# A change to a kernel

A Trainium2 kernel in raw Bass. Each change is traced through the code before it is run; then its result is given, and at the end why.

## The inputs

From the reference program:

~~~python
kernel_name = 'mk_flamingo_gated_d1_seqx_r8_ee8ec2'
~~~

The reference program's inputs, by name, type and shape:

~~~text
x: float32 [32, 128, 128]
ctx_1024: float32 [32, 128, 128]
g_xattn: float32 [1]
g_ffn: float32 [1]
L0_xattn_Wqkv: float32 [128, 384]
L0_xattn_bqkv: float32 [384]
L0_xattn_Wqkv_aux: float32 [128, 384]
L0_xattn_bqkv_aux: float32 [384]
L0_xattn_Wo: float32 [128, 128]
L0_xattn_bo: float32 [128]
L0_xattn_g: float32 [16]
L0_ffn_gate_w: float32 [64, 128]
L0_ffn_gate_bias: float32 [64]
L0_ffn_We_gate: float32 [64, 128, 64]
L0_ffn_We_up: float32 [64, 128, 64]
L0_ffn_We_down: float32 [64, 64, 128]
L0_ffn_Ws_gate: float32 [128, 64]
L0_ffn_Ws_up: float32 [128, 64]
L0_ffn_Ws_down: float32 [64, 128]
~~~

## The kernel

This version passes the check below. Parts that the changes do not touch are left out, as marked.

~~~python
from contextlib import ExitStack
import numpy as np
import concourse.bass as bass
from concourse import mybir
P = 128
NB = 32
NS = 8
NTOK = NB * P
SCALE = float(1.0 / np.sqrt(8.0))
MDIV = 16.0
# ... lines 11 to 20 stand in the diff
        self.h = handle
        self.n = 0
class Queue:
# ... lines 24 to 26 left out
    def wait(self, toks):
        for t in toks:
            if t is None:
                continue
            s, v = t
            if self.reached.get(id(s), 0) < v:
                self.reached[id(s)] = v
                self._w(s.h, v)
    def _w(self, h, v):
        self.q.append(lambda e: e.wait_ge(h, v))
    def put(self, fn, after=(), sig=None, by=1):
        self.wait(after)
# ... lines 39 to 43 left out
        self.q.append(lambda e: fn(e).then_inc(h, by))
# ... lines 45 to 48 left out
class Ops:
    def __init__(self):
        self.pe, self.act, self.dve, self.pool, self.sp = Queue(), Queue(), Queue(), Queue(), Queue()
    def mm(self, out, lhsT, rhs, start=True, stop=True, after=(), sig=None):
        return self.pe.put(lambda e: e.matmul(out, lhsT, rhs, start=start, stop=stop), after, sig)
    def tr(self, out, in_, ident, after=(), sig=None):
        return self.pe.put(lambda e: e.transpose(out, in_, ident), after, sig)
    def actf(self, out, in_, func, bias=0.0, scale=1.0, after=(), sig=None):
        return self.act.put(lambda e: e.activation(out, in_, func, bias=bias, scale=scale), after, sig)
    def acopy(self, out, in_, after=(), sig=None):
        return self.act.put(lambda e: e.copy(out, in_), after, sig)
    def copy(self, q, out, in_, after=(), sig=None):
        return q.put(lambda e: e.tensor_copy(out, in_), after, sig)
    def tt(self, q, out, a, b, op, after=(), sig=None):
        return q.put(lambda e: e.tensor_tensor(out, a, b, op), after, sig)
    def ts(self, q, out, a, s1, s2, op0, op1, after=(), sig=None):
        if s2 is None:
            return q.put(lambda e: e.tensor_scalar(out, a, s1, None, op0), after, sig)
        return q.put(lambda e: e.tensor_scalar(out, a, s1, s2, op0, op1), after, sig)
    def stt(self, out, a, s, b, op0, op1, after=(), sig=None):
        return self.dve.put(lambda e: e.scalar_tensor_tensor(out, a, s, b, op0, op1), after, sig)
    def red(self, out, in_, op, after=(), sig=None):
        return self.dve.put(lambda e: e.tensor_reduce(out, in_, AX_X, op), after, sig)
    def recip(self, out, in_, after=(), sig=None):
        return self.dve.put(lambda e: e.reciprocal(out, in_), after, sig)
    def memset(self, q, out, v, after=(), sig=None):
# ... lines 75 to 83 stand in the diff
        def sb(name, shape, dt=F32):
            return st.enter_context(nc.sbuf_tensor(name, shape, dt))
        def sem(name):
            return Sem(st.enter_context(nc.semaphore(name)))
        pe_w = sem("pe_w")
        pe_s = sem("pe_s")
        pe_st = sem("pe_st")
        pe_pv = sem("pe_pv")
        ac_w = sem("ac_w")
        ac_e = sem("ac_e")
        dv_w = sem("dv_w")
        dv_m = sem("dv_m")
        pl_w = sem("pl_w")
# ... lines 97 to 103 stand in the diff
        wOl = sb("wOl", [P, P], F16)
        wGh = sb("wGh", [P, 192], F16)
        wGl = sb("wGl", [P, 192], F16)
        wSh = sb("wSh", [64, P], F16)
        wSl = sb("wSl", [64, P], F16)
# ... lines 109 to 113 left out
        TBO = sb("TBO", [P, P])
        TT = sb("TT", [P, 2])
        G2 = sb("G2", [P, 16, 2])
        ones = sb("ones", [1, P])
        small = sb("small", [P, 32])
        ident = cst[:, 0:P]
        XS = [sb(f"XS{i}", [P, 4, P]) for i in range(4)]
        CX = [sb(f"CX{i}", [P, 512]) for i in range(2)]
        CT = [sb(f"CT{i}", [P, 2, 512], F16) for i in range(3)]
        XN = sb("XN", [P, 4, P])
        XT = [sb(f"XT{i}", [P, 2, 512], F16) for i in range(3)]
        F = [sb(f"F{i}", [P, 512]) for i in range(2)]
# ... lines 126 to 132 stand in the diff
        E = [sb(f"E{i}", [P, 512]) for i in range(5)]
        OP = [sb(f"OP{i}", [P, 512]) for i in range(2)]
        R = [sb(f"R{i}", [P, 16, 2]) for i in range(2)]
        RG = [sb(f"RG{i}", [P, 16, 2]) for i in range(2)]
        NR = [sb(f"NR{i}", [P, 16, 2, 8]) for i in range(2)]
# ... lines 138 to 143 stand in the diff
        mv1 = sb("mv1", [P, 4, 2])
        rs1 = sb("rs1", [P, 4])
        st2 = sb("st2", [P, 4, 6])
# ... lines 147 to 153 stand in the diff
        EX1 = sb("EX1", [P, 4, 64])
        SG = sb("SG", [P, 4, 64])
        SC = sb("SC", [P, 4, 64])
# ... lines 157 to 167 left out
        GR = sb("GR", [P, 4, 12])
        G8 = sb("G8", [P, 4, 8])
        PN = sb("PN", [P, 4, 8])
        MS = sb("MS", [P, 4, 64])
        M8 = sb("M8", [P, 4, 8])
        MR = sb("MR", [P, 4, 64])
# ... lines 174 to 180 stand in the diff
        s_w = sem("s_w")
        s_wst = [sem(f"s_wst{i}") for i in range(2)]
        o.dma(SP, wstage[:, 0:640], wA, sig=s_w)
# ... lines 184 to 189 stand in the diff
        s_x = [sem(f"s_x{i}") for i in range(4)]
        s_c = [sem(f"s_c{i}") for i in range(2)]
        x_in, c_in = {}, {}
        x_done, cx_done = {}, {}
        def load(s):
            x_in[s] = o.dma(SP, XS[s % 4][:, :, :], x[4 * s:4 * s + 4].rearrange("b t d -> t b d"),
                            after=[x_done.get(s - 4)], sig=s_x[s % 4])
            c_in[s] = o.dma(SP, CX[s % 2][:, :], ctxT[:, 512 * s:512 * s + 512],
                            after=[cx_done.get(s - 2)], sig=s_c[s % 2])
        load(0)
        load(1)
        wh = o.acopy(wAh[:, :], wstage[:, 0:640], after=[w_in], sig=ac_w)
        wl = o.tt(DV, wAl[:, :], wstage[:, 0:640], wAh[:, :], ALU.subtract, after=[w_in, wh], sig=dv_w)
        wA_ok = [wh, wl]
        woh = o.acopy(wOh[:, :], wstage[:, 640:768], sig=ac_w)
        wgh = o.acopy(wGh[:, :], wstage[:, 768:960], sig=ac_w)
        wol = o.tt(PL, wOl[:, :], wstage[:, 640:768], wOh[:, :], ALU.subtract, after=[w_in, woh], sig=pl_w)
        wgl = o.tt(PL, wGl[:, :], wstage[:, 768:960], wGh[:, :], ALU.subtract, after=[wgh], sig=pl_w)
        wO_ok, wG_ok = [woh, wol], [wgh, wgl]
        wsh = o.acopy(wSh[:, :], wstage[0:64, 960:1088], sig=ac_w)
        wsl = o.tt(PL, wSl[:, :], wstage[0:64, 960:1088], wSh[:, :], ALU.subtract, after=[wsh], sig=pl_w)
        wS_ok = [wsh, wsl]
        for i in range(2):
# ... lines 213 to 219 stand in the diff
            pad_z = o.memset(DV, QB[i][:, :, :, :], 0.0, sig=dv_w)
        on1 = o.memset(PL, ones[:, :], 1.0, sig=pl_w)
        gs_c = o.memset(PL, GS[:, :, 8:12], BIG, sig=pl_w)
        mh_c = o.memset(PL, mh[:, :], -0.5, sig=pl_w)
# ... lines 224 to 230 stand in the diff
        a1 = o.actf(TT[:, :], bcT[:, 208:210], ACT.Tanh, after=[bct], sig=ac_w)
        a2 = o.actf(small[:, 0:16], bcT[:, 192:208], ACT.Exp, scale=-1.0, after=[bct], sig=ac_w)
        a3 = o.actf(gcol[:, 0:1], colT[:, 5:6], ACT.Exp, scale=-1.0, after=[w_in], sig=ac_w)
        d = o.ts(DV, small[:, 0:16], small[:, 0:16], 1.0, None, ALU.add, None, after=[a2], sig=dv_w)
        d2 = o.ts(DV, gcol[:, 0:1], gcol[:, 0:1], 1.0, None, ALU.add, None, after=[a3], sig=dv_w)
        g1 = o.recip(G2[:, :, 1], small[:, 0:16], after=[d], sig=dv_w)
        d3 = o.recip(gcol[:, 1:2], gcol[:, 0:1], after=[d2], sig=dv_w)
        g_ok = o.ts(DV, G2[:, :, 0], G2[:, :, 1], -1.0, 1.0, ALU.mult, ALU.add, after=[g1], sig=dv_w)
        d4 = o.tt(DV, gcol[:, 2:3], colT[:, 4:5], colT[:, 3:4], ALU.subtract, after=[w_in], sig=dv_w)
# ... lines 240 to 244 left out
        tbo = o.ts(DV, TBO[:, :], psD[:, 0:P], TT[:, 0:1], None, ALU.mult, None, after=[t, a1], sig=dv_w)
        psD_free = [tbo]
        bias64 = bcT[:, 128:192]
        free = {"A": psD_free, "C": [], "V": []}
        pad_ok, xt_ok, ct_ok = {}, {}, {}
        s_pad = [sem(f"s_pad{i}") for i in range(2)]
        s_pada = [sem(f"s_pada{i}") for i in range(2)]
        last_st = {}
        last_s = {}
        last_v = {}
        hl_used = {}
# ... lines 256 to 265 left out
                def f():
                    st_["st", b] = o.dve.put(lambda e: e.bn_stats(st1[:, b, :], X[:, b, :]), [x_in[s], rs_done.get(s - 1)], dv_w)
                return f
            def aggr(b):
                def f():
                    st_["mv"] = o.dve.put(lambda e: e.bn_aggr(mv1[:, b, :], st1[:, b, :]), [st_["st", b]], dv_w)
# ... lines 272 to 276 left out
                def f():
                    t = o.ts(DV, XN[:, b, :], X[:, b, :], mv1[:, b, 0:1], rs1[:, b:b + 1], ALU.subtract, ALU.mult,
                             after=[st_["rs"], xtr_done.get(s - 1)], sig=dv_w)
                    st_["xn"] = xn_done[s] = rs_done[s] = t
# ... lines 281 to 287 left out
                def f():
                    for b in (2 * h, 2 * h + 1):
                        t = o.tr(psA[:, 128 * b:128 * b + 128], XN[:, b, :], ident,
                                 after=[st_["xn"], w_in] + free["A"], sig=pe_w)
                    st_["t"] = xtr_done[s] = t
# ... lines 293 to 301 left out
                def f():
                    w = wA_ok + (xt_ok[s] if k < 2 else ct_ok[s]) + free["A"]
                    o.mm(psA[:, :], wAh[:, c0:c0 + P], src[:, 0, :], stop=False, after=w)
                    o.mm(psA[:, :], wAh[:, c0:c0 + P], src[:, 1, :], start=False, stop=False)
# ... lines 306 to 339 left out
        rs_done, xn_done, xtr_done, f_free = {}, {}, {}, [None, None]
        smax = {}
        m_ok = {}
        nS = [0]
        s_m = [sem(f"s_m{i}") for i in range(2)]
# ... lines 345 to 404 left out
        e_free, op_free, op_ok, o_ok = {}, {}, {}, {}
# ... lines 406 to 420 left out
        def otail(b):
# ... lines 422 to 424 left out
                def f():
                    for i in (2 * k, 2 * k + 1):
                        t = o.tr(psC[:, 128 * i:128 * i + 128], OP[b % 2][:, 128 * i:128 * i + 128], ident,
                                 after=[op_ok[b]] + free["C"], sig=pe_w)
                    c["t"] = op_free[b] = t
# ... lines 430 to 443 left out
            def l():
                dst = O[s % 2][:, q, :].rearrange("p (h r) -> p h r", h=16)
                n4 = NR[b % 2]
                o_ok[b] = o.tt(DV, dst, n4[:, :, 0, :], n4[:, :, 1, :], ALU.add,
                               after=[c["n"], otr_done.get(s - 2)], sig=dv_w)
            return [(3, g(0)), (4, g(1)), (5, h), (6, k), (7, l)]
        c_rg, c_nr, otr_done = {}, {}, {}
        of_free, x2_done, xf_free, cw_ok, x1_ok, x2t_ok = [None], {}, [None], {}, {}, {}
        rt = {}
# ... lines 453 to 458 stand in the diff
            def otr(h):
                def f():
                    for b in (2 * h, 2 * h + 1):
                        t = o.tr(psD[:, 128 * b:128 * b + 128], O[s % 2][:, b, :], ident,
                                 after=[o_ok[4 * s + 3]] + free["A"], sig=pe_w)
                    c["t"] = otr_done[s] = t
                return f
            def ots():
                a, b, d = split(psD[:, :], OF[:, :], OT[:, 0, :], OT[:, 1, :], [c["t"], y_done.get(s - 1)], [of_free[0]])
# ... lines 468 to 486 left out
            def stats(b):
                def f():
                    c["st", b] = o.dve.put(lambda e: e.bn_stats(st2[:, b, :], X1[:, 4 * s + b, :]), [x1_ok[s]], dv_w)
                return f
            def aggr(b):
                def f():
                    c["mv"] = o.dve.put(lambda e: e.bn_aggr(mv2[:, b, :], st2[:, b, :]), [c["st", b]], dv_w)
                return f
            def rstd():
                t = o.ts(PL, rs2[:, :], mv2[:, :, 1], EPS, None, ALU.add, None, after=[c["mv"]], sig=pl_w)
# ... lines 497 to 509 stand in the diff
                a, b, d = split(psD[:, :], XF[:, :], X2T[:, s, 0, :], X2T[:, s, 1, :], [c["t"]], [xf_free[0]])
                free["A"] = [a]
                xf_free[0] = d
                x2t_ok[s] = [b, d]
            def logits():
                for b in range(4):
                    d = psD[:, 64 * b:64 * b + 64]
                    sl = slice(128 * b, 128 * b + 128)
# ... lines 518 to 530 left out
                def f():
                    c["sg"] = o.recip(SG[:, b, :], EX1[:, b, :], after=[c["e1"], rt.get("ws")], sig=dv_w)
                    rt["sg"] = c["sg"]
# ... lines 534 to 542 left out
                def f():
                    c[name] = o.tt(DV, out, a, b, op, after=[c[k] for k in after] + [rt.get("gs")], sig=dv_w)
# ... lines 545 to 560 left out
                def f():
                    c["g8", b] = o.dve.put(lambda e: e.max(G8[:, b, :], GS[:, b, :]), [c["gs"]], dv_w)
                return f
            def gmark(b):
                def f():
                    c["gr"] = o.dve.put(lambda e: e.match_replace(GR[:, b, :], G8[:, b, :], GS[:, b, :], -BIG),
                                        [c["g8", b]], dv_w)
                    rt["gr"] = c["gr"]
# ... lines 569 to 578 left out
                def f():
                    c["m8", b] = o.dve.put(lambda e: e.max(M8[:, b, :], MS[:, b, :]), [c["ms"]], dv_w)
                return f
            def emark(b):
                def f():
                    c["mr"] = o.dve.put(lambda e: e.match_replace(MR[:, b, :], M8[:, b, :], MS[:, b, :], -2.0 * BIG),
                                        [c["m8", b]], dv_w)
                return f
            def w1():
                c["ws"] = o.stt(WS[:, :, :].rearrange("p b c -> p (b c)"), MR[:, :, :].rearrange("p b c -> p (b c)"),
                                -2.0 * BIG, SG[:, :, :].rearrange("p b c -> p (b c)"), ALU.is_equal, ALU.mult,
                                after=[c["mr"]], sig=dv_w)
                rt["ws"] = c["ws"]
            def w2():
                c["sm"] = o.red(sm[:, :], WS[:, :, :], ALU.add, after=[c["ws"]], sig=dv_w)
            def w3():
# ... lines 595 to 603 stand in the diff
            plan += [(13 + b // 2, norm(b)) for b in b4] + [(15, xtr(0)), (16, xtr(1)), (17, xts)]
            plan += [(21, logits), (22, expl), (22, r1)] + [(24 + b, r2(b)) for b in b4] + [(28, r2b)]
# ... lines 606 to 646 stand in the diff
            bS, bT = slot // 8, slot // 8 - LAG
            if bS < NB:
                score(bS, g, a)
            if 0 <= bT < NB:
                tscore(bT, g, a)
            elif pvq:
                pv(*pvq.pop(0))
            while due.get(slot):
# ... lines 655 to 741 stand in the diff
                SP.play(e)
            @block.gpsimd
            def _(e):
                PL.play(e)
# ... lines 746 to 754 left out
def layout(inputs):
    I = {k: np.asarray(v) for k, v in inputs.items()}
# ... lines 757 to 760 left out
    W, Wa = I['L0_xattn_Wqkv'], I['L0_xattn_Wqkv_aux']
    b, ba = I['L0_xattn_bqkv'], I['L0_xattn_bqkv_aux']
    wA = np.concatenate([W[:, perm], W[:, 128 + perm], W[:, 256:384], Wa[:, 128 + perm], Wa[:, 256:384]], 1)
    gh = I['L0_xattn_g']
    z = np.zeros(128, np.float32)
    cols = np.stack([b[perm], b[128 + perm], ba[128 + perm], b[256:384], ba[256:384], np.repeat(gh, 8), z, z], 1)
# ... lines 767 to 781 stand in the diff
    from concourse.bass_utils import run_bass_kernel_spmd as _run
    laid = layout(inputs)
    nc = _bacc.Bacc("TRN2", target_bir_lowering=False, num_devices=1)
    arrays, args = {}, []
    for name in _ORDER:
        a = laid[name]
        arrays[f"in_{name}_dram"] = a
        args.append(nc.dram_tensor(f"in_{name}_dram", a.shape, _mybir.dt.from_np(a.dtype), kind="ExternalInput").ap())
    args.append(nc.dram_tensor("out_0_dram", (NB, P, P), F32, kind="ExternalOutput").ap())
# ... lines 791 to 793 left out
~~~

## The check

Each version is built for the chip and then run in the instruction-level simulator with its race detector on. The run must end, and the outputs must be finite and agree with the reference within bounds. A version can fail by a data race, a semaphore race, a deadlock, NaN or inf, wrong values, a read of memory that it has not written, or a refusal by the build. The simulator fills memory that was never written with NaN and refuses most reads of bytes that still belong to an earlier tile. The race detector takes semaphore waits and drains, with what follows from them, as order. Queue order serves between TensorE's matmuls and transposes, except in the row-tile case below; on another engine it does not order a compute instruction's write after an earlier compute instruction's read, whatever the distance. It also counts as data races, when nothing orders them, two engines on one PSUM bank and 32-partition quadrant, reads included; two matmuls from different row tiles of one tiling mode into one bank and quadrant; and two Pool instructions in which different Q7 cores both read or both write the same 16 partitions, the cores being counted from each operand's start partition. A wait on an engine's compute instruction covers its earlier compute instructions. Most reads of SBUF or PSUM bytes last written under another tensor's name are refused, padding included.

## Change 1, to the kernel above

~~~diff
--- before.py
+++ after.py
@@ -11,10 +11,19 @@
 EPS = 1e-5
 BIG = 1.0e30
 LAG = 2
+NG = 8
+REG = NTOK + P
+DUMMY = NG * REG
+NBLK = 4 * NTOK // P + NG - 1
+NDV = 12
+TABC = 32 + 2 * NBLK + 19 + 4 * NBLK + NG
+RW = P + NG * 9
 ALU = mybir.AluOpType
 ACT = mybir.ActivationFunctionType
 F32 = mybir.dt.float32
 F16 = mybir.dt.float16
+I32 = mybir.dt.int32
+U32 = mybir.dt.uint32
 AX_X = mybir.AxisListType.X
 class Sem:
     def __init__(self, handle):
@@ -75,9 +84,15 @@
         return q.put(lambda e: e.memset(out, v), after, sig)
     def dma(self, q, out, in_, after=(), sig=None):
         return q.put(lambda e: e.dma_start(out, in_), after, sig, by=16)
+    def scatter(self, dram, idx, src, op, after=(), sig=None):
+        return self.pool.put(lambda e: e.indirect_dma_start(dram, bass.IndirectOffsetOnAxis(idx, 0), src, None,
+                                                            compute_op=op), after, sig, by=16)
+    def reg(self, q, cell, src, lo, hi, after=()):
+        q.put(lambda e: cell.append(e.value_load(src, min_val=lo, max_val=hi)), after)
+        return cell
 def bc(ap, shape):
     return ap.to_broadcast(shape)
-def program(nc, x, ctxT, wA, wO, wG, wSd, cols, row, wEg, wEu, wEd, consts, out):
+def program(nc, x, ctxT, wA, wO, wG, wSd, cols, row, wEg, wEu, wEd, consts, c16, tokc, tabc, out):
     o = Ops()
     PE, AC, DV, PL, SP = o.pe, o.act, o.dve, o.pool, o.sp
     with ExitStack() as st:
@@ -97,7 +112,9 @@
         wstage = sb("wstage", [P, 640 + P + 192 + P])
         WG = sb("WG", [P, 2, 4096], F16)
         wst = [sb(f"wst{i}", [P, 512]) for i in range(2)]
-        cst = sb("cst", [P, P])
+        cst = sb("cst", [P, P + 32])
+        TRI = sb("TRI", [P, 2 * P + 1], F16)
+        TOK = sb("TOK", [P, NB + 1], U32)
         wAh = sb("wAh", [P, 640], F16)
         wAl = sb("wAl", [P, 640], F16)
         wOh = sb("wOh", [P, P], F16)
@@ -126,7 +143,6 @@
         HL = [sb(f"HL{i}", [P, 2, 512], F16) for i in range(3)]
         QB = [sb(f"QB{i}", [P, 4, 4, 512], F16) for i in range(2)]
         KP = [[sb(f"KP{i}_{a}", [P, 4, 512], F16) for a in range(2)] for i in range(2)]
-        mrow = sb("mrow", [1, 512], F16)
         M = [sb(f"M{i}", [P, 32]) for i in range(2)]
         mT = [sb(f"mT{i}", [32, P], F16) for i in range(2)]
         V = [sb(f"V{i}", [P, 16, 2, 32]) for i in range(2)]
@@ -138,6 +154,7 @@
         O = [sb(f"O{i}", [P, 4, P]) for i in range(2)]
         OF = sb("OF", [P, 512])
         OT = sb("OT", [P, 2, 512], F16)
+        mrow = OT[0:1, 0, :]
         XB = sb("XB", [P, 4, P])
         X1 = sb("X1", [P, NB, P])
         st1 = sb("st1", [P, 4, 6])
@@ -147,7 +164,16 @@
         mv2 = sb("mv2", [P, 4, 2])
         rs2 = sb("rs2", [P, 4])
         mh = sb("mh", [P, 4])
-        X2 = sb("X2", [P, 4, P])
+        ROW = [sb(f"ROW{i}", [P, 4, RW]) for i in range(3)]
+        TBC = wstage[0:NG, 0:TABC]
+        PAD = wstage[:, TABC:TABC + RW]
+        GM = [sb(f"GM{i}", [P, 4, 8], F16) for i in range(2)]
+        CU = [sb(f"CU{i}", [P, 4, 8], F16) for i in range(2)]
+        CUT = sb("CUT", [P, 8], F16)
+        KY = sb("KY", [P, 4, 8])
+        K8 = sb("K8", [P, 4, 8])
+        IX = [sb(f"IX{i}", [P, 4, 4], U32) for i in range(3)]
+        CWR = sb("CWR", [P, 8, 9])
         XF = sb("XF", [P, 512])
         X2T = sb("X2T", [P, NS, 2, 512], F16)
         EX = sb("EX", [P, 4, 64])
@@ -174,7 +200,8 @@
         WS = sb("WS", [P, 4, 64])
         sm = sb("sm", [P, 4])
         sr = sb("sr", [P, 4])
-        CW = sb("CW", [P, NB, 64])
+        XD = nc.dram_tensor("xd", (DUMMY + P, RW), F32).ap()
+        ACC = nc.dram_tensor("acc", (NTOK + P, P), F32).ap()
         ps = [st.enter_context(nc.psum_tensor(f"ps{i}", [P, 512], F32)) for i in range(8)]
         psS, psT, psO, psA, psC, psV = ps[0:2], ps[2:4], ps[4], ps[5], ps[6], ps[7]
         psD = psA
@@ -184,6 +211,8 @@
         o.dma(SP, wstage[:, 640:768], wO, sig=s_w)
         o.dma(SP, wstage[:, 768:960], wG, sig=s_w)
         o.dma(SP, cst[:, :], consts, sig=s_w)
+        o.dma(SP, TRI[:, :], c16, sig=s_w)
+        o.dma(SP, TOK[:, :], tokc, sig=s_w)
         o.dma(SP, colT[:, :], cols, sig=s_w)
         o.dma(SP, wstage[0:64, 960:1088], wSd, sig=s_w)
         w_in = o.dma(SP, rowT[:, :], row, sig=s_w)
@@ -213,7 +242,7 @@
             v_z = o.memset(PL, V[i][:, :, :, :], 0.0, sig=pl_w)
             v_z = o.memset(PL, V[i][:, :, 0, 8:9], 1.0, after=[v_z], sig=pl_w)
             v_z = o.memset(PL, V[i][:, :, 1, 17:18], 1.0, after=[v_z], sig=pl_w)
-        m_c = o.memset(PL, mrow[:, :], -MDIV, sig=pl_w)
+        m_c = o.memset(PL, mrow, -MDIV, sig=pl_w)
         for i in range(2):
             for a in range(2):
                 pad_z = o.memset(DV, KP[i][a][:, :, :], 0.0, sig=dv_w)
@@ -224,7 +253,7 @@
         s_mc = sem("s_mc")
         for i in range(2):
             for a in range(2):
-                m_const = o.dma(SP, KP[i][a][96 + a:97 + a, :, :], bc(mrow[:, :].unsqueeze(1), [1, 4, 512]),
+                m_const = o.dma(SP, KP[i][a][96 + a:97 + a, :, :], bc(mrow.unsqueeze(1), [1, 4, 512]),
                                 after=[m_c, pad_z], sig=s_mc)
         t = o.mm(psD[:, 0:210], ones[:, :], rowT[:, :], after=[w_in, on1], sig=pe_w)
         bct = o.copy(DV, bcT[:, :], psD[:, 0:210], after=[t], sig=dv_w)
@@ -453,6 +482,8 @@
         def tail(s):
             c = {}
             Xs = XS[s % 4]
+            row = ROW[s % 3]
+            cells = row[:, :, P:RW].rearrange("p b (g c) -> p b g c", g=8)
             def xb():
                 c["xb"] = o.tt(PL, XB[:, :, :], Xs[:, :, :], bc(TBO[:, :].unsqueeze(1), [P, 4, P]), ALU.add,
                                after=[x_in[s], tbo, x1_ok.get(s - 1)], sig=pl_w)
@@ -497,13 +528,13 @@
                 c["rs"] = o.tt(PL, rs2[:, :], rs2[:, :], mh[:, :], ALU.pow, after=[t], sig=pl_w)
             def norm(b):
                 def f():
-                    c["x2"] = o.ts(DV, X2[:, b, :], X1[:, 4 * s + b, :], mv2[:, b, 0:1], rs2[:, b:b + 1],
-                                   ALU.subtract, ALU.mult, after=[c["rs"], x2tr.get(s - 1)], sig=dv_w)
+                    c["x2"] = o.ts(DV, row[:, b, 0:P], X1[:, 4 * s + b, :], mv2[:, b, 0:1], rs2[:, b:b + 1],
+                                   ALU.subtract, ALU.mult, after=[c["rs"], x2tr.get(s - 3), sc_ok.get(s - 3)], sig=dv_w)
                 return f
             def xtr(h):
                 def f():
                     for b in (2 * h, 2 * h + 1):
-                        t = o.tr(psD[:, 128 * b:128 * b + 128], X2[:, b, :], ident, after=[c["x2"]] + free["A"], sig=pe_w)
+                        t = o.tr(psD[:, 128 * b:128 * b + 128], row[:, b, 0:P], ident, after=[c["x2"]] + free["A"], sig=pe_w)
                     c["t"] = x2tr[s] = t
                 return f
             def xts():
@@ -595,9 +626,54 @@
                 c["sm"] = o.ts(DV, sm[:, :], sm[:, :], 0.4, 0.4e-20, ALU.mult, ALU.add, after=[c["sm"]], sig=dv_w)
             def w4():
                 c["sr"] = o.recip(sr[:, :], sm[:, :], after=[c["sm"]], sig=dv_w)
+            def w4b():
+                c["sr"] = o.ts(DV, sr[:, :], sr[:, :], TT[:, 1:2], None, ALU.mult, None, after=[c["sr"], a1], sig=dv_w)
             def w5():
-                cw_ok[s] = o.tt(DV, CW[:, 4 * s:4 * s + 4, :], WS[:, :, :], bc(sr[:, :].unsqueeze(2), [P, 4, 64]), ALU.mult,
-                                after=[c["sr"]], sig=dv_w)
+                cw_ok[s] = o.tt(DV, cells[:, :, :, 0:8], WS[:, :, :].rearrange("p b (g i) -> p b g i", g=8),
+                                bc(sr[:, :].unsqueeze(2).unsqueeze(3), [P, 4, 8, 8]), ALU.mult,
+                                after=[c["sr"], sc_ok.get(s - 3)], sig=dv_w)
+            def dest():
+                t = TOK[:, 4 * s:4 * s + 4].unsqueeze(2).unsqueeze(3)
+                c["id"] = o.copy(PL, cells[:, :, :, 8:9].bitcast(U32), bc(t, [P, 4, 8, 1]), after=[w_in, sc_ok.get(s - 3)], sig=pl_w)
+            def picked():
+                c["gm"] = o.ts(DV, GM[s % 2][:, :, :], GR[:, :, 0:8], -BIG, None, ALU.is_equal, None,
+                               after=[c["gr"], pos_done.get(s - 2)], sig=dv_w)
+                rt["gm"] = c["gm"]
+            def cum(k):
+                def f():
+                    w = [c["gm"], pos_done.get(s - 2), rt.get("cu"), cu_z]
+                    if k == 0 and s > 0:
+                        a, b = CU[(s - 1) % 2][:, 3, :], GM[(s - 1) % 2][:, 3, :]
+                    elif k > 0:
+                        a, b = CU[s % 2][:, k - 1, :], GM[s % 2][:, k - 1, :]
+                    else:
+                        rt["cu"] = cu_z
+                        return
+                    rt["cu"] = o.tt(DV, CU[s % 2][:, k, :], a, b, ALU.add, after=w, sig=dv_w)
+                return f
+            def pos():
+                d = psV[:, 384:416]
+                o.mm(d, TRI[:, 0:P], GM[s % 2][:, :, :], stop=False, after=[c["gm"], rt["cu"], w_in] + free["V"])
+                c["po"] = pos_done[s] = o.mm(d, TRI[:, P:2 * P], CU[s % 2][:, :, :], start=False, sig=pe_w)
+            def key1():
+                c["ky"] = o.tt(DV, KY[:, :, :], psV[:, 384:416].rearrange("p (b g) -> p b g", b=4),
+                               cst[:, P:P + 32].rearrange("p (b g) -> p b g", b=4), ALU.add,
+                               after=[c["po"], rt.get("k8")], sig=dv_w)
+                free["V"] = free["V"] + [c["ky"]]
+            def key2():
+                c["ky"] = o.tt(DV, KY[:, :, :], KY[:, :, :], GM[s % 2][:, :, :], ALU.mult, after=[c["ky"]], sig=dv_w)
+            def kmax(b):
+                def f():
+                    c["k8"] = rt["k8"] = o.dve.put(lambda e: e.max(K8[:, b, :], KY[:, b, :]), [c["ky"], rt.get("ix")], dv_w)
+                return f
+            def index():
+                c["ix"] = rt["ix"] = o.ts(DV, IX[s % 3][:, :, :], K8[:, :, 0:4], -1.0, None, ALU.add, None,
+                                          after=[c["k8"], sc_ok.get(s - 3)], sig=dv_w)
+            def send(b, k):
+                def f():
+                    sc_ok[s] = o.scatter(XD, IX[s % 3][:, b, k:k + 1], row[:, b, :], ALU.bypass,
+                                         after=[c["ix"], cw_ok[s], c["id"], c["x2"]], sig=s_sc[s % 3])
+                return f
             b4 = range(4)
             plan = [(0, xb), (0, otr(0)), (1, otr(1)), (2, ots), (5, y(0)), (6, y(1)), (7, x1)]
             plan += [(8 + b // 2, stats(b)) for b in b4] + [(10, aggr(b)) for b in b4] + [(11, rstd)]
@@ -606,41 +682,100 @@
             plan += [(29 + i, d) for i, d in enumerate(duels)] + [(39, gsum)]
             plan += [(40 + b // 2, gmax(b)) for b in b4] + [(42 + b // 2, gmark(b)) for b in b4] + [(44, pen), (45, mask)]
             plan += [(46 + b // 2, emax(b)) for b in b4] + [(48 + b // 2, emark(b)) for b in b4]
-            return plan + [(50, w1), (51, w2), (52, w3), (53, w4), (54, w5)]
-        y_done, x2tr = {}, {}
+            plan += [(45, picked), (45, dest)] + [(46 + k // 2, cum(k)) for k in b4] + [(50, pos), (51, key1), (52, key2)]
+            plan += [(50, w1), (51, w2), (52, w3), (53, w4), (53, w4b), (54, w5)]
+            plan += [(53 + b // 2, kmax(b)) for b in b4] + [(55, index)]
+            return plan + [(56 + 3 * (4 * b + k) // 2, send(b, k)) for b in b4 for k in b4]
+        y_done, x2tr, sc_ok, pos_done = {}, {}, {}, {}
+        s_sc = [sem(f"s_sc{i}") for i in range(3)]
+        cu_z = o.memset(DV, CU[0][:, 0, :], 0.0, sig=dv_w)
         WU, WD = [QB[i][:, :, :, :].rearrange("p a b c -> p (a b c)").rearrange("p (h c) -> p h c", h=2) for i in range(2)]
-        wst_used, we_ok = {}, []
+        wst_used, w_got, we_ok = {}, {}, {}
         def wload(i):
             k, c = divmod(i, 8)
             src = (wEg, wEu, wEd)[k][:, 512 * c:512 * c + 512]
-            return o.dma(SP, wst[i % 2][:, :], src, after=[wst_used.get(i - 2)], sig=s_wst[i % 2])
+            w_got[i] = o.dma(SP, wst[i % 2][:, :], src, after=[wst_used.get(i - 2)], sig=s_wst[i % 2])
         def wsplit(i):
             k, c = divmod(i, 8)
             dst = [(WG, WU, WD)[k][:, p, :] for p in range(2)]
             sl = slice(512 * c, 512 * c + 512)
-            h = o.acopy(dst[0][:, sl], wst[i % 2][:, :], after=[w_got[i], last_st.get(NB - 1)], sig=ac_w)
-            wst_used[i] = o.tt(PL, dst[1][:, sl], wst[i % 2][:, :], dst[0][:, sl], ALU.subtract, after=[w_got[i], h], sig=pl_w)
-            we_ok[:] = [h, wst_used[i]]
-        w_got = {}
+            q, sg = ((PL, pl_w), (DV, dv_w), (DV, dv_w))[k] if i % 2 else ((PL, pl_w), (DV, dv_w), (PL, pl_w))[k]
+            free_q = [None, last_st.get(27), last_st.get(31)][k]
+            h = o.acopy(dst[0][:, sl], wst[i % 2][:, :], after=[w_got[i], free_q], sig=ac_w)
+            wst_used[i] = o.tt(q, dst[1][:, sl], wst[i % 2][:, :], dst[0][:, sl], ALU.subtract, after=[w_got[i], h], sig=sg)
+            we_ok[k, i % 2] = wst_used[i]
+        SA, HA, HTA = F, CX, HL[0:2]
+        RA = [XN[:, :, :], XS[0][:, :, :]]
+        s_sh = [sem(f"s_sh{i}") for i in range(2)]
+        sh_dma, sh = {}, {}
+        def shared(s):
+            c = {}
+            i = s % 2
+            up, tr, dn = psS[i], psT[i], (psO, psC)[i]
+            quiet = [smax[8 * NB - 1], e_free[8 * NB - 1], op_ok[NB - 1], f_free[0], f_free[1], cx_done[NS - 1],
+                     hl_used[0], hl_used[1], hl_used[2], c_nr[NB - 1]]
+            v = up[:, :].rearrange("p (b c) -> p b c", b=4)
+            def a():
+                for b in range(4):
+                    sl = slice(128 * b, 128 * b + 128)
+                    xh, xl = X2T[:, s, 0, sl], X2T[:, s, 1, sl]
+                    o.mm(v[:, b, :], xh, wGh[:, 64:192], stop=False, after=x2t_ok[s] + wG_ok + quiet + [sh.get(("h", s - 2))])
+                    o.mm(v[:, b, :], xh, wGl[:, 64:192], start=False, stop=False)
+                    c["t"] = o.mm(v[:, b, :], xl, wGh[:, 64:192], start=False, sig=pe_w)
+            def b():
+                sv, hv = SA[i][:, 0:256].rearrange("p (b c) -> p b c", b=4), HA[i][:, 0:256].rearrange("p (b c) -> p b c", b=4)
+                c["s"] = o.actf(sv, v[:, :, 0:64], ACT.Silu, after=[c["t"], sh.get(("h", s - 2))] + quiet, sig=ac_w)
+                c["h"] = sh["h", s] = o.tt(DV, hv, sv, v[:, :, 64:128], ALU.mult,
+                                           after=[c["s"], sh.get(("t", s - 2))] + quiet, sig=dv_w)
+            def t():
+                for b in range(4):
+                    c["t"] = sh["t", s] = o.tr(tr[0:64, 128 * b:128 * b + 128], HA[i][:, 64 * b:64 * b + 64], ident,
+                                               after=[c["h"], sh.get(("l", s - 2))], sig=pe_w)
+            def d():
+                hi, lo = HTA[i][0:64, 0, :], HTA[i][0:64, 1, :]
+                c["hi"] = o.acopy(hi, tr[0:64, :], after=[c["t"], sh.get(("y", s - 2))], sig=ac_w)
+                c["lo"] = sh["l", s] = o.tt(DV, lo, tr[0:64, :], hi, ALU.subtract, after=[c["hi"]], sig=dv_w)
+            def y():
+                for b in range(4):
+                    sl = slice(128 * b, 128 * b + 128)
+                    hh, hl = HTA[i][0:64, 0, sl], HTA[i][0:64, 1, sl]
+                    o.mm(dn[:, sl], hh, wSh[:, :], stop=False, after=[c["hi"], c["lo"], sh.get(("x", s - 2))] + wS_ok)
+                    o.mm(dn[:, sl], hh, wSl[:, :], start=False, stop=False)
+                    c["y"] = sh["y", s] = o.mm(dn[:, sl], hl, wSh[:, :], start=False, sig=pe_w)
+            def x():
+                r = RA[i]
+                c["x"] = sh["x", s] = o.stt(r, dn[:, :].rearrange("p (b d) -> p b d", b=4), TT[:, 1:2], X1[:, 4 * s:4 * s + 4, :],
+                                            ALU.mult, ALU.add, after=[c["y"], sh_dma.get(s - 2), x_done[4]] + quiet, sig=dv_w)
+                sh_dma[s] = o.dma(SP, ACC[512 * s:512 * s + 512, :].rearrange("(b t) d -> t b d", b=4), r,
+                                  after=[c["x"]], sig=s_sh[i])
+            return [(0, a), (1, b), (3, t), (4, d), (6, y), (7, x)]
         due = {}
+        s_tb = sem("s_tb")
+        w_gone = [wl, wol, wgl, wsl, wh, woh, wgh, wsh, tbo]
+        tb_in = o.dma(SP, TBC, tabc, after=w_gone, sig=s_tb)
         def at(slot, plan):
             for d, f in plan:
                 due.setdefault(slot + d, []).append(f)
+        def later(slot, f, *args):
+            at(slot, [(0, lambda: at(slot, f(*args)))])
         for d, f in front(0):
             f()
         order = [(g, a) for g in range(4) for a in range(2)]
         for s in range(1, NS):
             if s + 1 < NS:
                 at(32 * (s - 1), [(0, (lambda s: lambda: load(s))(s + 1))])
-            at(32 * (s - 1), [(0, (lambda s: lambda: at(32 * (s - 1), front(s)))(s))])
+            later(32 * (s - 1), front, s)
         at(0, [(d, f) for d, f in vproj(-1)])
         for b in range(NB):
             at(8 * (b + LAG - 1), vproj(b))
             at(8 * (b + LAG + 1), otail(b))
         for s in range(NS):
             at(8 * (4 * s + LAG + 5), tail(s))
-        for i in range(8):
-            at(8 + 20 * i, [(0, (lambda i: lambda: w_got.__setitem__(i, wload(i)))(i)), (5, (lambda i: lambda: wsplit(i))(i))])
+        wslot = [8 + 20 * i for i in range(8)] + [256 + 2 * i for i in range(8)] + [281 + 3 * i for i in range(8)]
+        for i in range(24):
+            at(wslot[i], [(0, (lambda i: lambda: wload(i))(i)), (5 if i < 8 else 1, (lambda i: lambda: wsplit(i))(i))])
+        for s in range(NS - 1):
+            later(282 + 4 * s, shared, s)
         slot = 0
         while due or slot < 8 * (NB + LAG):
             g, a = order[slot % 8]
@@ -655,87 +790,174 @@
                 due[slot].pop(0)()
             due.pop(slot, None)
             slot += 1
-        psG, psU, psH, psY = ps[0:2], ps[2:4], ps[4:6], ps[6:8]
-        SS, HC = E[0:3], [F[0], F[1], OF]
-        HT = [HL[0], HL[1], HL[2]]
-        YO = [XN[:, 0, :], XN[:, 1, :]]
-        ax = [cw_ok[NS - 1], x1_ok[NS - 1], hl_used[0], hl_used[2], f_free[0], f_free[1], of_free[0], e_free[max(e_free)]]
-        ss_ok, hm_ok, hc_ok, ht_hi, ht_lo, up_ok, tr_ok, dn_ok, y_ok = {}, {}, {}, {}, {}, {}, {}, {}, {}
-        s_out = [sem(f"s_out{i}") for i in range(2)]
-        o_out = {}
-        blocks = [(t, g) for t in range(NB) for g in range(9)]
+        for d, f in shared(NS - 1):
+            f()
+        tb = TBC[:, :]
+        TAB = KP[0][0][:, :, :].rearrange("p g t -> p (g t)").bitcast(I32)[0:1, 0:4 * NBLK + NG]
+        I1, I128 = tb[:, 32:32 + NBLK], tb[:, 32 + NBLK:32 + 2 * NBLK]
+        q0 = 32 + 2 * NBLK
+        cbase, cg, tri8, eye8, one8 = tb[:, q0:q0 + 1], tb[:, q0 + 1:q0 + 2], tb[:, q0 + 2:q0 + 10], tb[:, q0 + 10:q0 + 18], tb[:, q0 + 18:q0 + 19]
+        crow = TBC[0:1, q0 + 19:q0 + 19 + 4 * NBLK + NG]
+        sc8 = small[0:8, :]
+        TW = E[3][0:8, :], E[4][0:8, :]
+        n8, nb8, before, st8, end8, c1, c2 = [sc8[:, i:i + 1] for i in range(7)]
+        cnt = rt["cut"] = o.tt(DV, CUT[:, :], CU[1][:, 3, :], GM[1][:, 3, :], ALU.add, after=[rt["cu"], rt["gm"]], sig=dv_w)
+        e_done = [e_free[8 * NB - 1]]
+        bank = psS[0]
+        quiet = [sh["h", 6], sh["h", 7]]
+        one = TRI[:, 2 * P:2 * P + 1]
+        o.mm(bank[0:8, 0:1], CUT[:, :], one, after=[cnt] + quiet)
+        t = o.mm(bank[0:8, 1:2], CU[1][:, 0, :], one, sig=pe_w)
+        t = o.copy(DV, sc8[:, 0:3:2], bank[0:8, 0:2], after=[t], sig=dv_w)
+        CM = TW[0][:, 0:32]
+        t2 = o.ts(DV, CM, tb[:, 0:32], n8, None, ALU.is_lt, None, after=[t, tb_in] + e_done, sig=dv_w)
+        t2 = o.red(nb8, CM, ALU.add, after=[t2], sig=dv_w)
+        t3 = o.mm(bank[0:8, 2:3], tri8, nb8, after=[t2], sig=pe_w)
+        t3 = o.copy(DV, st8, bank[0:8, 2:3], after=[t3], sig=dv_w)
+        t4 = o.tt(DV, end8, st8, nb8, ALU.add, after=[t3], sig=dv_w)
+        t5 = o.stt(c1, st8, -128.0, cbase, ALU.mult, ALU.add, after=[t3], sig=dv_w)
+        t6 = o.stt(c2, st8, 128.0, before, ALU.mult, ALU.add, after=[t3], sig=dv_w)
+        IN = TW[1][:, 0:NBLK]
+        W4 = [TW[1][:, NBLK * (i + 1):NBLK * (i + 2)] for i in range(2)] + [TW[0][:, NBLK * i:NBLK * (i + 1)] for i in range(2)]
+        W5 = TW[0][:, 2 * NBLK:2 * NBLK + 8]
+        t = o.ts(DV, IN, I1, st8, None, ALU.is_ge, None, after=[t4], sig=dv_w)
+        t = o.stt(IN, I1, end8, IN, ALU.is_lt, ALU.mult, after=[t], sig=dv_w)
+        o.stt(W4[0], I128, c1, IN, ALU.add, ALU.mult, after=[t, t5], sig=dv_w)
+        o.ts(DV, W4[1], IN, cg, None, ALU.mult, None, sig=dv_w)
+        t = o.ts(DV, W4[2], I1, st8, -1.0, ALU.is_equal, ALU.add, sig=dv_w)
+        o.tt(DV, W4[2], W4[2], IN, ALU.mult, after=[t], sig=dv_w)
+        t = o.ts(DV, W4[3], I128, 128.0, c2, ALU.add, ALU.is_gt, after=[t6], sig=dv_w)
+        o.tt(DV, W4[3], W4[3], IN, ALU.mult, after=[t], sig=dv_w)
+        t = o.ts(DV, W5, eye8, n8, None, ALU.mult, None, sig=dv_w)
+        o.mm(bank[0:1, 0:2 * NBLK], one8, TW[1][:, NBLK:3 * NBLK], after=[t])
+        t = o.mm(psS[1][0:1, 0:2 * NBLK + NG], one8, TW[0][:, 0:2 * NBLK + NG], sig=pe_w)
+        o.tt(DV, TAB[:, 0:2 * NBLK], bank[0:1, 0:2 * NBLK], crow[:, 0:2 * NBLK], ALU.add, after=[t], sig=dv_w)
+        tab = o.tt(DV, TAB[:, 2 * NBLK:], psS[1][0:1, 0:2 * NBLK + NG], crow[:, 2 * NBLK:], ALU.add, sig=dv_w)
+        def entry(k, n):
+            return TAB[0:1, NBLK * k + n:NBLK * k + n + 1]
+        pz = o.memset(PL, PAD[:, :], 0.0, after=w_gone, sig=pl_w)
+        pz2 = o.copy(PL, PAD[:, P:RW].rearrange("p (g c) -> p g c", g=8)[:, :, 8:9].bitcast(U32),
+                     bc(TOK[:, NB:NB + 1].unsqueeze(1), [P, 8, 1]), after=[pz, w_in], sig=pl_w)
+        s_pd = sem("s_pd")
+        o.dma(SP, ACC[NTOK:NTOK + P, :], PAD[:, 0:P], after=[pz2], sig=s_pd)
+        pd = o.dma(SP, XD[DUMMY:DUMMY + P, :], PAD[:, :], after=[pz2], sig=s_pd)
+        for g in range(NG):
+            r = o.reg(SP, [], entry(4, g), 0, g * REG + NTOK, after=[tab])
+            pd = SP.put((lambda r: lambda e: e.dma_start(XD[bass.ds(r[0], P), :], PAD[:, :]))(r), [pz2], s_pd, by=16)
+        psG, psU, psH, psX, psY = ps[0:2], ps[2:4], ps[4:6], ps[6], ps[7]
+        SS, HC, HT = E[0:3], [F[0], F[1], OF, CX[0]], HL
+        XR = [XS[1][:, i, :] for i in range(4)]
+        YO = [XS[2][:, i, :] for i in range(4)] + [XS[3][:, i, :] for i in range(4)]
+        XH = [XT[2][:, :, 128 * i:128 * i + 128] for i in range(4)]
+        ax = [tab, sh["x", 7], sh["x", 6], sh["y", 7], x1_ok[NS - 1], x_done[NS - 1], last_v[NB - 1], of_free[0], c_nr[NB - 1],
+              e_free[8 * NB - 1], free["V"][-1], free["V"][0], xf_free[0], cw_ok[NS - 1]] + free["A"]
+        s_xr = [sem(f"s_xr{i}") for i in range(4)]
+        s_y = [sem(f"s_y{i}") for i in range(2)]
+        xr_in, xt2, xh_ok, xl_ok, ss_ok, hm_ok, hc_ok, up_ok, tr_ok = {}, {}, {}, {}, {}, {}, {}, {}, {}
+        ht_hi, ht_lo, dn_ok, y_ok, sc2 = {}, {}, {}, {}, {}
+        def rows(n):
+            r = o.reg(SP, [], entry(0, n), 0, DUMMY)
+            gr = o.reg(SP, [], entry(1, n), 0, NG - 1)
+            late = o.reg(SP, [], entry(3, n), 0, 1)
+            w = ax if n < 4 else []
+            SP.wait([pd, sc_ok[NS - 2], sc_ok[NS - 3]])
+            h = s_sc[(NS - 1) % 3].h
+            v4 = sc_ok[NS - 4][1]
+            SP.q.append(lambda e: e.wait_ge(h, late[0] * (sc_ok[NS - 1][1] - v4) + v4))
+            SP._w(xt_free(n)[0].h, xt_free(n)[1])
+            SP.put(lambda e: e.dma_start(XR[n % 4], XD[bass.ds(r[0], P), 0:P]), w + [xt2.get(n - 4)], s_xr[n % 4], by=16)
+            xr_in[n] = SP.put(lambda e: e.dma_start(CWR[:, n % 8, :], XD[bass.ds(r[0], P), bass.ds(gr[0] * 9 + P, 9)]),
+                              [sc2.get(n - 8), hc_ok.get(n - 8)], s_xr[n % 4], by=16)
+        def xt_free(n):
+            return xt2.get(n - 4) or tab
+        def xturn(n):
+            d = psX[:, 128 * (n % 4):128 * (n % 4) + 128]
+            xt2[n] = o.tr(d, XR[n % 4], ident, after=[xr_in[n], xl_ok.get(n - 1)] + (ax if n < 4 else []), sig=pe_w)
+            hi, lo = XH[n % 4][:, 0, :], XH[n % 4][:, 1, :]
+            xh_ok[n] = o.acopy(hi, d, after=[xt2[n], up_ok.get((n - 4, 1))] + (ax if n < 4 else []), sig=ac_w)
+            xl_ok[n] = o.tt(DV, lo, d, hi, ALU.subtract, after=[xh_ok[n]], sig=dv_w)
         def up(n):
-            t, g = blocks[n]
-            s, q = divmod(t, 4)
-            xh, xl = X2T[:, s, 0, 128 * q:128 * q + 128], X2T[:, s, 1, 128 * q:128 * q + 128]
-            w = x2t_ok[s] + we_ok + [hm_ok.get(n - 2)] + (ax if n < 2 else [])
+            xh, xl = XH[n % 4][:, 0, :], XH[n % 4][:, 1, :]
+            r = o.reg(PE, [], entry(1, n), 0, NG - 1, after=[tab])
+            w = [xh_ok[n], xl_ok[n], hm_ok.get(n - 2)] + (ax + list(we_ok.values()) + [x2t_ok[NS - 1][0]] if n < 2 else [])
             for k, bank in ((0, psG[n % 2]), (1, psU[n % 2])):
-                if g < 8:
-                    d = bank[:, :]
-                    wh, wl = [(WG, WU)[k][:, p, 512 * g:512 * g + 512] for p in range(2)]
-                else:
-                    d = bank[:, 0:64]
-                    wh, wl = wGh[:, 64 + 64 * k:128 + 64 * k], wGl[:, 64 + 64 * k:128 + 64 * k]
-                o.mm(d, xh, wh, stop=False, after=w)
-                o.mm(d, xh, wl, start=False, stop=False)
-                up_ok[n, k] = o.mm(d, xl, wh, start=False, sig=pe_w)
+                W = (WG, WU)[k]
+                def m(x, p, start, after=(), sig=None):
+                    def f(e):
+                        return e.matmul(bank[:, :], x, W[:, p, bass.ds(r[0] * 512, 512)], start=start, stop=sig is not None)
+                    return PE.put(f, after, sig)
+                m = (lambda bank, W: lambda x, p, start, after=(), sig=None: PE.put(
+                    lambda e: e.matmul(bank[:, :], x, W[:, p, bass.ds(r[0] * 512, 512)], start=start, stop=sig is not None),
+                    after, sig))(bank, W)
+                m(xh, 0, True, w)
+                m(xh, 1, False)
+                up_ok[n, k] = m(xl, 0, False, (), pe_w)
         def mid(n):
-            t, g = blocks[n]
-            c = 512 if g < 8 else 64
-            ss_ok[n] = o.actf(SS[n % 3][:, 0:c], psG[n % 2][:, 0:c], ACT.Silu, after=[up_ok[n, 0], hm_ok.get(n - 3)] + ax, sig=ac_w)
-            hm_ok[n] = hc_ok[n] = o.tt(DV, HC[n % 3][:, 0:c], SS[n % 3][:, 0:c], psU[n % 2][:, 0:c], ALU.mult,
-                                       after=[up_ok[n, 1], ss_ok[n], tr_ok.get(n - 3)] + ax, sig=dv_w)
-            if g < 8:
-                v = HC[n % 3][:, :].rearrange("p (e f) -> p e f", e=8)
-                hc_ok[n] = o.tt(PL, v, v, bc(CW[:, t, 8 * g:8 * g + 8].unsqueeze(2), [P, 8, 64]), ALU.mult,
-                                after=[hm_ok[n]] + ax, sig=pl_w)
+            w = ax if n < 4 else []
+            ss_ok[n] = o.actf(SS[n % 3][:, :], psG[n % 2][:, :], ACT.Silu, after=[up_ok[n, 0], hm_ok.get(n - 3)] + w, sig=ac_w)
+            hm_ok[n] = o.tt(DV, HC[n % 4][:, :], SS[n % 3][:, :], psU[n % 2][:, :], ALU.mult,
+                            after=[up_ok[n, 1], ss_ok[n], tr_ok.get(n - 4)] + w, sig=dv_w)
+            v = HC[n % 4][:, :].rearrange("p (e f) -> p e f", e=8)
+            q, sg = (DV, dv_w) if n < NDV else (PL, pl_w)
+            hc_ok[n] = o.tt(q, v, v, bc(CWR[:, n % 8, 0:8].unsqueeze(2), [P, 8, 64]), ALU.mult,
+                            after=[hm_ok[n], xr_in[n]], sig=sg)
         def turn(n):
-            t, g = blocks[n]
             bank = psH[n % 2]
-            w = [hc_ok[n], ht_lo.get(n - 2)]
-            if g < 8:
-                for i in range(4):
-                    tr_ok[n] = o.tr(bank[:, 128 * i:128 * i + 128], HC[n % 3][:, 128 * i:128 * i + 128], ident, after=w, sig=pe_w)
-                v, hi, lo = bank[:, :], HT[n % 3][:, 0, :], HT[n % 3][:, 1, :]
-            else:
-                tr_ok[n] = o.tr(bank[0:64, 0:128], HC[n % 3][:, 0:64], ident, after=w, sig=pe_w)
-                v, hi, lo = bank[0:64, 0:128], HT[n % 3][0:64, 0, 0:128], HT[n % 3][0:64, 1, 0:128]
-            ht_hi[n] = o.acopy(hi, v, after=[tr_ok[n], dn_ok.get(n - 3)], sig=ac_w)
-            ht_lo[n] = o.tt(DV, lo, v, hi, ALU.subtract, after=[ht_hi[n]], sig=dv_w)
+            for i in range(4):
+                tr_ok[n] = o.tr(bank[:, 128 * i:128 * i + 128], HC[n % 4][:, 128 * i:128 * i + 128], ident,
+                                after=[hc_ok[n], ht_lo.get(n - 2)], sig=pe_w)
+            hi, lo = HT[n % 3][:, 0, :], HT[n % 3][:, 1, :]
+            ht_hi[n] = o.acopy(hi, bank[:, :], after=[tr_ok[n], dn_ok.get(n - 3)], sig=ac_w)
+            ht_lo[n] = o.tt(DV, lo, bank[:, :], hi, ALU.subtract, after=[ht_hi[n]], sig=dv_w)
         def down(n):
-            t, g = blocks[n]
-            d = psY[t % 2][:, 0:P]
-            w = [ht_hi[n], ht_lo[n], y_ok.get(t - 2)]
-            if g < 8:
-                for i in range(4):
-                    hh, hl = HT[n % 3][:, 0, 128 * i:128 * i + 128], HT[n % 3][:, 1, 128 * i:128 * i + 128]
-                    sl = slice(128 * (4 * g + i), 128 * (4 * g + i) + 128)
-                    o.mm(d, hh, WD[:, 0, sl], start=g == 0 and i == 0, stop=False, after=w)
-                    o.mm(d, hh, WD[:, 1, sl], start=False, stop=False)
-                    dn_ok[n] = o.mm(d, hl, WD[:, 0, sl], start=False, stop=False, sig=pe_w)
-            else:
-                hh, hl = HT[n % 3][0:64, 0, 0:P], HT[n % 3][0:64, 1, 0:P]
-                o.mm(d, hh, wSh[:, :], start=False, stop=False, after=w + wS_ok)
-                o.mm(d, hh, wSl[:, :], start=False, stop=False)
-                dn_ok[n] = o.mm(d, hl, wSh[:, :], start=False, stop=True, sig=pe_w)
-                y_ok[t] = o.stt(YO[t % 2], d, TT[:, 1:2], X1[:, t, :], ALU.mult, ALU.add,
-                                after=[dn_ok[n], o_out.get(t - 2)], sig=dv_w)
-                o_out[t] = o.dma(SP, out[t], YO[t % 2], after=[y_ok[t]], sig=s_out[t % 2])
-        for i in range(8, 24):
-            w_got[i] = wload(i)
-            if i >= 9:
-                wsplit(i - 1)
-        wsplit(23)
-        N = len(blocks)
-        for n in range(N + 3):
-            if n < N:
+            d = psY[:, 128 * (n % 4):128 * (n % 4) + 128]
+            r = o.reg(PE, [], entry(1, n), 0, NG - 1)
+            w = [ht_hi[n], ht_lo[n], y_ok.get(n - 1)]
+            for i in range(4):
+                for h, p in ((0, 0), (0, 1), (1, 0)):
+                    x = HT[n % 3][:, h, 128 * i:128 * i + 128]
+                    start, stop = (i, h, p) == (0, 0, 0), (i, h) == (3, 1)
+                    f = (lambda x, i, p, start, stop: lambda e: e.matmul(
+                        d, x, WD[:, p, bass.ds(r[0] * 512 + 128 * i, 128)], start=start, stop=stop))(x, i, p, start, stop)
+                    t = PE.put(f, w, pe_w if stop else None)
+                    w = []
+            dn_ok[n] = t
+            y_ok[n] = o.acopy(YO[n % 8], d, after=[dn_ok[n], sc2.get(n - 8)], sig=ac_w)
+        tick = NR[0][0:1, 0, 0, 0:1]
+        rt["tick"] = o.memset(PL, tick, 0.0, after=[o_ok[NB - 2]], sig=pl_w)
+        def add(n):
+            PL.wait([pd, pz2, sh_dma[NS - 1], sh_dma[NS - 2]] if n == 0 else [sc2.get(n - 2)])
+            if n in (1, 2):
+                PL.wait([sc2[n - 1]])
+            elif n > 2:
+                first = o.reg(PL, [], entry(2, n), 0, 1, after=[tab])
+                s1, v1 = sc2[n - 1]
+                PL.q.append(lambda e: e.wait_ge(s1.h, first[0] * 16 + (v1 - 16)))
+                rt["tick"] = o.tt(PL, tick, tick, tick, ALU.add, after=[rt.get("tick")], sig=pl_w)
+            sc2[n] = o.scatter(ACC, CWR[:, n % 8, 8:9].bitcast(U32), YO[n % 8], ALU.add, after=[y_ok[n], xr_in[n]], sig=s_y[n % 2])
+        for n in range(3):
+            rows(n)
+        xturn(0)
+        for n in range(NBLK + 4):
+            if n < NBLK:
+                if n + 3 < NBLK:
+                    rows(n + 3)
                 up(n)
                 mid(n)
-            if 1 <= n < N + 1:
-                turn(n - 1)
-            if 2 <= n < N + 2:
-                down(n - 2)
-        SP.wait([o_out[NB - 1], o_out[NB - 2]])
+                if n + 1 < NBLK:
+                    xturn(n + 1)
+            if 2 <= n < NBLK + 2:
+                turn(n - 2)
+            if 3 <= n < NBLK + 3:
+                down(n - 3)
+            if n >= 4:
+                add(n - 4)
+        s_o = sem("s_o")
+        for i in range(4):
+            t = o.dma(SP, out[8 * i:8 * i + 8].rearrange("b (t u) d -> (b t) (u d)", u=8),
+                      ACC[1024 * i:1024 * i + 1024, :].rearrange("(t u) d -> t (u d)", u=8),
+                      after=[sc2[NBLK - 1], sc2[NBLK - 2]], sig=s_o)
+        SP.wait([t])
         with nc.Block() as block:
             @block.sync
             def _(e):
@@ -767,15 +989,32 @@
     row = np.concatenate([I['L0_xattn_bo'], I['L0_ffn_gate_bias'], gh,
                           I['g_xattn'], I['g_ffn']])[None]
     wG = np.concatenate([I['L0_ffn_gate_w'].T, I['L0_ffn_Ws_gate'], I['L0_ffn_Ws_up']], 1)
-    consts = np.eye(128, dtype=np.float32)
+    g8, blk = np.arange(NG), np.arange(NBLK)
+    consts = np.concatenate([np.eye(128), np.tile(g8 * REG + 1, (128, 4))], 1).astype(np.float32)
+    c16 = np.concatenate([np.triu(np.ones((128, 128)), 1), np.ones((128, 129))], 1).astype(np.float16)
+    tokc = (np.arange(128)[:, None] + 128 * np.arange(NB + 1)[None]).astype(np.uint32)
+    tabc = np.zeros((NG, TABC), np.float32)
+    tabc[:, 0:32] = 128 * np.arange(32)
+    tabc[:, 32:32 + NBLK] = blk
+    tabc[:, 32 + NBLK:32 + 2 * NBLK] = 128 * blk
+    q = 32 + 2 * NBLK
+    tabc[:, q] = g8 * REG - DUMMY
+    tabc[:, q + 1] = g8
+    tabc[:, q + 2:q + 10] = np.triu(np.ones((8, 8)), 1)
+    tabc[:, q + 10:q + 18] = np.eye(8)
+    tabc[:, q + 18] = 1.0
+    q += 19
+    tabc[0, q:q + NBLK] = DUMMY
+    tabc[0, q + 2 * NBLK:q + 3 * NBLK] = 1.0
+    tabc[0, q + 4 * NBLK:q + 4 * NBLK + 8] = g8 * REG
     return dict(
         x=c(I['x']), ctxT=c(I['ctx_1024'].reshape(4096, 128).T), wA=c(wA), wO=c(I['L0_xattn_Wo']), wG=c(wG),
         wSd=c(I['L0_ffn_Ws_down']), cols=c(cols), row=c(row),
         wEg=c(I['L0_ffn_We_gate'].transpose(1, 0, 2).reshape(128, 4096)),
         wEu=c(I['L0_ffn_We_up'].transpose(1, 0, 2).reshape(128, 4096)),
         wEd=c(I['L0_ffn_We_down'].reshape(32, 128, 128).transpose(1, 0, 2).reshape(128, 4096)),
-        consts=c(consts))
-_ORDER = ["x", "ctxT", "wA", "wO", "wG", "wSd", "cols", "row", "wEg", "wEu", "wEd", "consts"]
+        consts=c(consts), c16=c(c16), tokc=c(tokc), tabc=c(tabc))
+_ORDER = ["x", "ctxT", "wA", "wO", "wG", "wSd", "cols", "row", "wEg", "wEu", "wEd", "consts", "c16", "tokc", "tabc"]
 def kernel(**inputs):
     import concourse.bacc as _bacc
     from concourse import mybir as _mybir
~~~

### Trace

1. The diff, in order.
- Constants: `REG`=4224, `DUMMY`=33792, `NBLK`=135, `TABC`=869, `RW`=200. New helpers are `scatter` and `reg`, and there are three inputs.
- Buffers: `TRI`, `TOK`, `ROW`, `GM`, `CU`, `KY`, `K8`, `IX` and `CWR` are new. `mrow` moves into `OT`, `TBC`/`PAD` into `wstage`. DRAM `XD` and `ACC` appear; `X2` and `CW` go.
- `tail`: rows are normalised in `ROW`, group positions use `psV[:, 384:416]`, and 16 scatters run per s on `s_sc[s % 3]`.
- Weights: splitting spreads over slots and over PL/DV. `shared` uses psS, psT, psO, psC and `s_sh`.
- A block table is built in `KP[0][0]`.
- The final loop covers 135 gathered blocks, accumulates into `ACC` with `s_y`, and copies to `out`.
- Host tables are added.

2. Space. Growth is about 9600+514+132+128+128+128+16+128+128+192+288 = 11382 bytes against 8192+2048+1024 = 11264 removed. It is small. `TABC+RW`=1069 fits the 1088 columns of `wstage`.

3. Does reusing `wstage` clobber weights? `tb_in` and `pz` wait on `w_gone`, which holds every listed split (`wl, wol, wgl, wsl` and the high halves). None of these needs a later SP instruction, so SP does not lock.

4. `mrow` as `OT[0:1, 0, :]`. It is filled by PL and read by four DMAs on `s_mc`. The first `ots` writes OT at slot 58, after `o_ok[3]`, which depends on scores over `KP`. The score's wait on `m_const` is left out. The chain is plausible and nothing printed breaks it.

5. Positions. `GM` is 1 where `GR` became -BIG: the top eight of twelve are four BIG constants and four groups. `TRI` with `triu(...,1)` counts earlier partitions, and the ones matrix times `CU` counts earlier blocks. For s=0, `CU[0][:,0]` is zeroed; for s=1, k=0 it takes `CU[0][3]+GM[0][3]`. For s=7 it uses buffer 1, which `CUT` also reads. CU values are at most 31 and exact in fp16. Keys stay below 33793, exact in fp32.

6. Can `picked(s+1)` overwrite a GM still read by `cum(0)` of s? It waits for `c["gr"]` of s+1, a later dv_w tick than that read, so it is covered. KY waits for `k8` and K8 for `ix`. The PSUM bank is guarded by `free["V"]` plus `c["ky"]`. Whether a vproj matmul lands between slots 50 and 51 of the tail lies in left-out lines.

7. `ROW` reuse. `norm`, `w5`, `dest` and `index` wait for `sc_ok.get(s - 3)`. The sends of s-3 end at offset 78-96 = -18, before `norm` at 13, so the token is the last one. Each s adds 256 to its semaphore and the next user waits for the full amount: `s_sc[1]` reads 256, 512, 768. The Trainium skill's DMA page says only the full count proves landing, and shared semaphores mislead when a wait is partial. Here each wait is for the whole batch.

8. Do scatters collide? Destination rows are g*REG+pos, unique per token and group. Pads cover g*REG+n to +127, disjoint from them. Max row is 33791+128, inside XD. `K8[...,0:4]` holds four nonzero keys.

9. Table. nb = number of 128j below n. `c1` gives row minus DUMMY, restored by `crow`. The first flag is 0 or -1, plus 1.0. Late is block end > `before`. W5 yields n plus g*REG. Total blocks are at most 128+7 = 135. `CM` shares bytes with `W4[2]`, but the DV queue has already waited on t4, later than the reduction. IN at 0:135 and W4 up to 405 fit 512 columns. TAB needs 548 of 1024 words. Its earlier PE readers are covered by the pe_w wait.

10. The tests on `late`. SP waits for s=6 and s=5 fully, and for 512 or 768 on `s_sc[1]`. Scatters of s=7 start only after `index(7)` saw 512, so no stray increment can meet 512. With late=0, the rows read all lie below `before` or, for dummy blocks, from row DUMMY on, untouched by s=7. Actual addresses are disjoint.

11. Gather. Two DMAs per block share `s_xr[n % 4]`; tokens are 32, 64 and so on. `rows(n)` waits for `xt2(n-4)`, which waited the earlier full value. For n=8, `rows(8)` runs in iteration 5, and `add(0)` ran in iteration 4, so `sc2[0]` exists. At n=134 `sc2[126]` exists likewise.

12. Banks. `up` waits `hm_ok(n-2)`, which follows Silu. `xturn` waits `xl_ok(n-1)`, `turn` waits `ht_lo(n-2)`, `down` waits `y_ok(n-1)`. First uses are behind `ax`: tab for psS, `sh["x",6/7]` for psO and psC, `free["A"]`, `free["V"]`. HC has four buffers with `tr_ok(n-4)`; HL readers are covered by `sh["y",7]`. XH waits `up_ok(n-4,1)`. YO waits `sc2(n-8)`.

13. Accumulation. The skill warns that an accumulating DMA beside another access of the same bytes loses updates, and that repeated indices within one DMA do too. Within one block tokens are unique and pads are 4096+j, distinct. Block n always waits for n-2. It waits for n-1 when first=1 through `first[0] * 16 + (v1 - 16)`; for n=3, v1=32, giving 32 or 16. With first=0 both blocks belong to one group and touch disjoint rows, since pads sit only in the last block. Dummy blocks carry first=1. Block 0 waits for `sh_dma` 6, 7 and `pd`.

14. Weights. `WU` is QB[0], freed by last_st(27) when split at slot 257; `WD` waits last_st(31). `we_ok[k, i % 2]` keeps the final tick for each engine in use. `shared` overwrites XN, whose PE readers precede `c["y"]`, and XS[0] after `x_done[4]`.

15. Legality. Pool touches only SBUF and DRAM. The DVE takes one PSUM input in `key1` and in the subtractions. The output of `w5` has three free dimensions. `pos` feeds a [P,4,8] operand into 32 flat columns, with equal counts; whether the builder wants equal shapes is not printed. Final output waits for `sc2[134]` and `sc2[133]`, both semaphores.

16. Forecast. No certain fault emerged. The riskiest access is the overlapped accumulate into `ACC`, closed by the register wait `e.wait_ge(s1.h, first[0] * 16 + (v1 - 16))`. Doubt remains over the runtime-valued waits and the hidden vproj slots. A pass is the likelier result.

Verdict before the run: it passes the check (chance of passing: 66 in 100).

### Result

The version passed the check.

## Why change 1 passed

A near version failed with a semaphore race:

~~~text
SemaphoreRace: DVE (I-15443) waits for semaphore $128 s_acc >= 80, which can be met by SP (I-385) (incremented it to 80) and also by SP (I-387) (incremented it to 96): on hardware the wait may pass after either.
~~~

From that version to this one (the hunks that bear on the fault; 3 others are left out):

~~~diff
--- before.py
+++ after.py
@@ -707,5 +707,5 @@
         SA, HA, HTA = F, CX, HL[0:2]
         RA = [XN[:, :, :], XS[0][:, :, :]]
-        s_acc = sem("s_acc")
+        s_sh = [sem(f"s_sh{i}") for i in range(2)]
         sh_dma, sh = {}, {}
         def shared(s):
@@ -748,5 +748,5 @@
                                             ALU.mult, ALU.add, after=[c["y"], sh_dma.get(s - 2), x_done[4]] + quiet, sig=dv_w)
                 sh_dma[s] = o.dma(SP, ACC[512 * s:512 * s + 512, :].rearrange("(b t) d -> t b d", b=4), r,
-                                  after=[c["x"]], sig=s_acc)
+                                  after=[c["x"]], sig=s_sh[i])
             return [(0, a), (1, b), (3, t), (4, d), (6, y), (7, x)]
         due = {}
@@ -840,6 +840,5 @@
                      bc(TOK[:, NB:NB + 1].unsqueeze(1), [P, 8, 1]), after=[pz, w_in], sig=pl_w)
         s_pd = sem("s_pd")
-        o.dma(SP, ACC[NTOK:NTOK + P, :], PAD[:, 0:P], after=[pz2], sig=s_acc)
-        acc_ok = (s_acc, s_acc.n)
+        o.dma(SP, ACC[NTOK:NTOK + P, :], PAD[:, 0:P], after=[pz2], sig=s_pd)
         pd = o.dma(SP, XD[DUMMY:DUMMY + P, :], PAD[:, :], after=[pz2], sig=s_pd)
         for g in range(NG):
@@ -925,6 +924,8 @@
             dn_ok[n] = t
             y_ok[n] = o.acopy(YO[n % 8], d, after=[dn_ok[n], sc2.get(n - 8)], sig=ac_w)
+        tick = NR[0][0:1, 0, 0, 0:1]
+        rt["tick"] = o.memset(PL, tick, 0.0, after=[o_ok[NB - 2]], sig=pl_w)
         def add(n):
-            PL.wait([acc_ok, pz2] if n == 0 else [sc2.get(n - 2)])
+            PL.wait([pd, pz2, sh_dma[NS - 1], sh_dma[NS - 2]] if n == 0 else [sc2.get(n - 2)])
             if n in (1, 2):
                 PL.wait([sc2[n - 1]])
~~~

The easiest place to break was `shared(s)`: its result DMAs into `ACC` alternate two buffers, and `x()` waits only for `sh_dma.get(s - 2)`. The near version put all eight on `s_acc`. Its values are 16(s+1), so 80 belongs to s=4 and 96 to s=5. The DVE wait for 80 is therefore that of `x()` for s=6, the only printed DVE wait that takes the token of s=4. The DMA of s=5 may already be in flight by then and nothing orders it after s=4, so either can meet the wait, as the message says.

The line `s_sh = [sem(f"s_sh{i}") for i in range(2)]` with `sig=s_sh[i]` removes this. For s=6 the wait is `s_sh[0]` at 48, after s=0, 2 and 4. The next increment of that semaphore is the DMA of s=6, which needs `c["x"]` and so follows the wait. The rule stands in the message and in the Trainium skill's DMA page: two DMAs in flight on one semaphore, neither ordered after the other, can fill each other's count where a wait counts only one of them, so each slot here needs its own.

The `ACC` pad DMA moved to `s_pd`, whose readers wait for all ten increments (160). `add(0)` waits for `pd` and both last `sh_dma` tokens. The register wait in `add` holds too: at n=3 it is 32 or 16; `s_y[0]` gets no further increment beyond 32 until n=4, and Pool already waited for 16 at n=1.

On a chip. No chip run of this version is shown, and a pass in the simulator leaves that open.

The trace in hindsight. The forecast was right. Step 13 carried it, closing the overlapped accumulates and the start-up waits of block 0. The trace lists `s_sh` in step 1 and uses its last two tokens in step 13, but it never tests `sh_dma.get(s - 2)` against the DMA of s-1, the fault of the near version. Step 7 cites the right rule and applies it only to `s_sc`. Step 4 rested on the unseen score wait for `m_const`, step 6 left the vproj slots open, and step 15 left the shape of `pos` open. The pass settles these three for the check, as well as step 16's doubt about runtime-valued waits.

To carry over. When a change adds DMAs from alternating buffers and the reuse wait looks two DMAs back, check that each buffer has its own semaphore, or that the DMA in between is ordered after the wait or after the DMAs it counts, so that the DMA in between cannot meet the wait.
